# A change to a kernel

A Trainium2 kernel in raw Bass. Each change is traced through the code before it is run; then its result is given, and at the end why.

## The inputs

From the reference program:

~~~python
kernel_name = 'mk_audio_tower_d2_tok_audfeat512_r4_2c2135'
~~~

The reference program's inputs, by name, type and shape:

~~~text
x: float32 [16, 256, 128]
L0_tok_w_compress: float32 [64, 128, 1]
L0_tok_b_compress: float32 [64]
L0_tok_w_main: float32 [64, 64, 3]
L0_tok_b_main: float32 [64]
L0_tok_w_expand: float32 [128, 64, 1]
L0_tok_b_expand: float32 [128]
L0_tok_g_conv_norm: float32 [128]
L0_tok_b_conv_norm: float32 [128]
L0_tok_w_ff1: float32 [64, 128]
L0_tok_b_ff1: float32 [64]
L0_tok_w_ff2: float32 [128, 64]
L0_tok_b_ff2: float32 [128]
L0_tok_g_ff_norm: float32 [128]
L0_tok_b_ff_norm: float32 [128]
L0_attn_mk_w: float32 [128, 128]
L0_attn_mv_w: float32 [128, 128]
L0_attn_ln_g: float32 [128]
L0_attn_ln_b: float32 [128]
L0_attn_in_proj_w: float32 [512, 128]
L0_attn_conv_w: float32 [256, 4]
L0_attn_conv_b: float32 [256]
L0_attn_x_proj_w: float32 [40, 256]
L0_attn_dt_proj_w: float32 [256, 8]
L0_attn_dt_proj_b: float32 [256]
L0_attn_A_log: float32 [256, 16]
L0_attn_D: float32 [256]
L0_attn_out_proj_w: float32 [128, 256]
L0_ffn_router_w: float32 [128, 8]
L0_ffn_router_b: float32 [8]
L0_ffn_gate_up_proj: float32 [8, 128, 512]
L0_ffn_gate_up_proj_bias: float32 [8, 512]
L0_ffn_down_proj: float32 [8, 256, 128]
L0_ffn_down_proj_bias: float32 [8, 128]
L1_attn_ip_w: float32 [128, 128]
L1_attn_ip_b: float32 [128]
L1_attn_fw_ln_g: float32 [2, 128]
L1_attn_fw_ln_b: float32 [2, 128]
L1_attn_fw_slow_w: float32 [2, 1544, 128]
L1_attn_fw_out_w: float32 [2, 128, 512]
L1_attn_ff_ln_g: float32 [128]
L1_attn_ff_ln_b: float32 [128]
L1_attn_ff_w1: float32 [512, 128]
L1_attn_ff_b1: float32 [512]
L1_attn_ff_w2: float32 [128, 512]
L1_attn_ff_b2: float32 [128]
L1_ffn_gate_w: float32 [8, 128]
L1_ffn_w1: float32 [8, 128, 128]
L1_ffn_b1: float32 [8, 128]
L1_ffn_w2: float32 [8, 128, 128]
L1_ffn_b2: float32 [8, 128]
L1_ffn_sw1: float32 [128, 128]
L1_ffn_sb1: float32 [128]
L1_ffn_sw2: float32 [128, 128]
L1_ffn_sb2: float32 [128]
~~~

## The kernel

This version passes the check below. Parts that the changes do not touch are left out, as marked.

~~~python
from contextlib import ExitStack
import numpy as np
import concourse.bass as bass
from concourse import mybir
F32 = mybir.dt.float32
U32 = mybir.dt.uint32
BF16 = mybir.dt.bfloat16
ALU = mybir.AluOpType
ACT = mybir.ActivationFunctionType
AX = mybir.AxisListType.X
B, S, H = 16, 256, 128
L = S - 2
# ... lines 13 to 25 left out
LANES = 2
# ... lines 27 to 510 left out
def mamba(k, xm):
    nc = k.nc
    HV = range(2)
    with ExitStack() as ctx:
# ... lines 515 to 544 left out
        s = {n: sem(n) for n in (
            "conv", "xact", "z", "gate", "bc_sum", "split", "dtr_sum", "dtr", "dt_sum", "abs", "exp",
# ... lines 547 to 569 left out
        def _(pe):
# ... lines 571 to 601 left out
            def dt_half(t, h):
                pe.wait_ge(s["dtr"], t + 1)
                pe.wait_ge(s["split"], 4 * (t + 1))
# ... lines 605 to 619 left out
            def tile(t, u, before, more):
                steps = ahead(t + 1, 1 - u) if more else {}
                done, states = t * NS, t * DS
                def rows(n):
                    if n == 0:
                        pe.wait_ge(s["split"], 4 * (t + 1))
# ... lines 626 to 657 left out
        @block.scalar
        def _(act):
            act.wait_ge(loaded, N_LOADED)
            load_exp_ln(act)
            act.activation(a[:, :, :], a[:, :, :], ACT.Exp).then_inc(a_exp, 1)
            for h in HV:
                act.wait_ge(turned_w, h + 1)
                act.activation(w_tap[:, :, h, :], p[h][:, :].rearrange("p (t d) -> p t d", t=4),
                               ACT.Copy).then_inc(taps, 1)
            act.wait_ge(a_ready, 1)
            def xacts(t, q):
                for h in HV:
                    act.wait_ge(s["conv"], 2 * t + h + 1)
                    act.activation(xact[q][h][:, :], p[h][:, 0:W2], ACT.Silu, bias=vec[:, h, 0:1])\
                        .then_inc(s["xact"], 1)
            def gates(t, q):
                for h in HV:
                    act.wait_ge(s["z"], 2 * t + h + 1)
                    act.activation(gate[q][h][:, :], p[h][:, 0:W2], ACT.Silu).then_inc(s["gate"], 1)
            def keep_rank(t):
                act.wait_ge(s["dtr_sum"], t + 1)
                act.activation(dtr[:, :], p[1][0:DR, 0:W2], ACT.Copy).then_inc(s["dtr"], 1)
            def softplus(t, q):
                for h in HV:
                    act.wait_ge(s["dt_sum"], 2 * t + h + 1)
                    act.wait_ge(s["dt"], 2 * t)
                    act.activation(soft[h][:, :], p[h][:, 0:W2], ACT.Abs, bias=vec[:, h, 1:2])\
                        .then_inc(s["abs"], 1)
                for h in HV:
                    act.wait_ge(s["abs"], 2 * t + h + 1)
                    act.activation(soft[h][:, :], soft[h][:, :], ACT.Exp, scale=-1.0)\
                        .then_inc(s["exp"], 1)
                for h in HV:
                    act.wait_ge(s["exp"], 2 * t + h + 1)
                    act.activation(soft[h][:, :], soft[h][:, :], ACT.Ln, bias=1.0).then_inc(s["log"], 1)
            def ahead(t, q):
                return {8: lambda: (xacts(t, q), gates(t, q), load_exp_ln(act)),
                        11: lambda: keep_rank(t), 13: lambda: softplus(t, q)}
            for f in ahead(0, 0).values():
                f()
            def tile(t, u, before, more):
                steps = ahead(t + 1, 1 - u) if more else {}
                done, states = t * NS, t * DS
                if u == 0:
                    load_exp_ln(act)
                act.wait_ge(s["dt"], 2 * (t + 1))
                for n in range(DS):
                    for h in HV:
                        act.wait_ge(s["scan"], done + 2 * n - 7 + h if n >= 4 else done)
                        act.activation(da[h][n % 4][:, :], dt[u][h][:, :], ACT.Exp,
                                       scale=a[:, h, n:n + 1]).then_inc(s["da"], 1)
                    act.wait_ge(s["c"], states + n + 1)
                    act.wait_ge(s["hc"], done + 2 * (n - 1) if n >= 2 else done)
                    act.activation(c_kept[n % 2][:, :], c_all[n % 2][:, 0:W2], ACT.Copy)\
                        .then_inc(s["c_kept"], 1)
                    if n in steps:
                        steps[n]()
            run(act, tile)
        @block.gpsimd
        def _(pool):
            def tile(t, u, before, more):
                done, states = t * NS, t * DS
                for n in range(DS):
                    pool.wait_ge(s["c_kept"], states + n + 1)
                    for h in HV:
                        m = 2 * n + h
                        pool.wait_ge(s["scan"], done + m + 1)
                        pool.wait_ge(s["y_add"], done + m - 3 if m >= 4 else done)
                        pool.tensor_tensor(hc[m % 4][:, :], state[m % 4][:, :], c_kept[n % 2][:, :],
                                           ALU.mult).then_inc(s["hc"], 1)
            run(pool, tile)
        @block.vector
        def _(dve):
            dve.wait_ge(loaded, N_LOADED)
            for h in HV:
                for tap in range(4):
                    dve.tensor_scalar(scaled_in[:, h, tap, :], w_in[:, h, :], conv[:, h, tap:tap + 1],
                                      None, ALU.mult).then_inc(scaled_w, 1)
            dve.wait_ge(a_exp, 1)
            dve.tensor_scalar(a[:, :, :], a[:, :, :], -1.0, None, ALU.mult).then_inc(a_ready, 1)
# ... lines 738 to 749 stand in the diff
                    dve.tensor_tensor(dt[q][h][:, :], dt[q][h][:, :], soft[h][:, :], ALU.add)\
                        .then_inc(s["dt"], 1)
                for h in HV:
                    dve.wait_ge(s["dt"], 2 * t + h + 1)
# ... lines 754 to 760 stand in the diff
                dve.wait_ge(s["y_add"], (t + 1) * NS)
                for h in HV:
                    dve.scalar_tensor_tensor(y[h][:, :], xact[q][h][:, :], vec[:, h, 2:3],
                                             y_sum[h][:, 0:W2], ALU.mult, ALU.add)\
                        .then_inc(s["y_skip"], 1)
            def gated(t, q):
                for h in HV:
                    dve.wait_ge(s["y_skip"], 2 * t + h + 1)
                    dve.tensor_tensor(y[h][:, :], y[h][:, :], gate[q][h][:, :], ALU.mult)\
                        .then_inc(s["y"], 1)
            def add(t):
                dve.wait_ge(s["out"], t + 1)
                dve.tensor_tensor(k.h[:, cols(t, W2)], p[0][:, 0:W2], k.h[:, cols(t, W2)], ALU.add)\
                    .then_inc(s["added"], 1)
            def tile(t, u, before, more):
                steps = ahead(t + 1, 1 - u) if more else {}
                if before:
                    steps |= {0: lambda: skip(t - 1, 1 - u), 1: lambda: gated(t - 1, 1 - u),
                              3: lambda: add(t - 1)}
                done, states = t * NS, t * DS
                dve.wait_ge(s["dtx"], 2 * (t + 1))
                for n in range(DS):
                    for h in HV:
                        m = 2 * n + h
                        dve.wait_ge(s["b"], states + n + 1)
                        dve.wait_ge(s["scan"], done + m - 1 if m >= 2 else done)
                        dve.tensor_tensor(dbx[m % 2][:, :], b_all[n % 2][:, 0:W2], dtx[u][h][:, :],
                                          ALU.mult).then_inc(s["dbx"], 1)
                        dve.wait_ge(s["dbx"], done + m + 1)
                        dve.wait_ge(s["da"], done + m + 1)
                        dve.wait_ge(s["hc"], done + m - 3 if m >= 4 else done)
                        for b in range(2):
                            at = slice(b * L, (b + 1) * L)
                            ins = dve.tensor_tensor_scan(state[m % 4][:, at], da[h][n % 4][:, at],
                                                         dbx[m % 2][:, at], 0.0, ALU.mult, ALU.add)
                        ins.then_inc(s["scan"], 1)
                    if n in steps:
                        steps[n]()
            run(dve, tile)
            skip(NT - 1, (NT - 1) % 2)
            gated(NT - 1, (NT - 1) % 2)
            add(NT - 1)
def experts0(k):
    router(k, "route0", "router_w", "router_b", scores=False)
    nc = k.nc
    with ExitStack() as ctx:
        def sb(name, shape, dt=F32):
            return ctx.enter_context(nc.sbuf_tensor(f"ex0_{name}", shape, dt))
        def sem(name):
            return k.semaphore(ctx, f"ex0_{name}")
        gate_up, down = sb("gate_up", [H, E, 2 * I0]), sb("down", [H, E, 2, H])
        down_bias, bias = sb("down_bias", [E, H]), sb("bias", [H, E, 4])
        gate_scaled, up_one = sb("gate_scaled", [H, E, 2]), sb("up_one", [H, E, 2])
        sig = [sb(f"sig{n}", [H, W2]) for n in range(2)]
        gelu = [sb(f"gelu{n}", [H, W2]) for n in range(2)]
        inner = [sb(f"inner{n}", [H, W2]) for n in range(2)]
        weighted = [sb(f"weighted{n}", [H, W2]) for n in range(2)]
        psum = lambda n: ctx.enter_context(nc.psum_tensor(f"ex0_{n}", [128, 512], F32))
        gate, up = [psum("gate0"), psum("gate1")], [psum("up0"), psum("up1")]
        weight, total = [psum("weight0"), psum("weight1")], psum("total")
        loaded, ready = sem("loaded"), sem("ready")
        s = {n: sem(n) for n in ("gated", "upped", "spread", "sig", "gelu", "inner", "weighted",
                                 "downed", "added")}
        block = ctx.enter_context(nc.Block())
        halves = [(e, j) for e in range(E) for j in range(2)]
        NHF = len(halves)
        @block.sync
        def _(sp):
            for dst, src in ((gate_up[:, :, :], "gate_up"), (down[:, :, :, :], "down"),
                             (down_bias[:, :], "down_bias"), (bias[:, :, :], "gate_up_bias")):
                sp.dma_start(dst, k.ins[src]).then_inc(loaded, 16)
        @block.tensor
        def _(pe):
            pe.wait_ge(loaded, 64)
            with pe.Fori(0, NT) as t:
                done = t * NHF
                x = k.xn[:, cols(t, W2)]
                def down_half(n):
                    e, j = halves[n]
                    pe.wait_ge(s["weighted"], done + n + 1)
# ... lines 841 to 1043 left out
def fast_weights(k, layer):
    nc = k.nc
    tag = f"fw{layer}"
    NP = NH // 2
# ... lines 1048 to 1050 left out
    with ExitStack() as ctx:
# ... lines 1052 to 1063 left out
        both = lambda name, shape: [per(f"{name}{parity}_", shape) for parity in range(2)]
# ... lines 1065 to 1079 left out
        a_t = [sb(f"a_t{parity}", [128, LANES, 2, NP, 128]) for parity in range(2)]
# ... lines 1081 to 1084 left out
        bank = ctx.enter_context(nc.psum_tensor(f"{tag}_p", [128, 8, 512], F32))
# ... lines 1086 to 1092 left out
        PROJ_K, PROJ_Q, PROJ_V, BETA = (4, 5), (7, 3), (4, 5), 6
# ... lines 1094 to 1096 left out
        s = {n: sem(n) for n in (
# ... lines 1098 to 1100 left out
            "kb_t", "a_sum", "a_t", "qk_sum", "qk_even", "qk_copied", "qk_odd",
# ... lines 1102 to 1119 left out
        def _(sp):
# ... lines 1121 to 1124 left out
            def stage(b, par, prepares, substitutes, finishes):
# ... lines 1126 to 1137 left out
                if prepares:
                    chunks_ready, a_written = b * 2 + 2, b * (16 * NB) + 16 * NB
                    work_out(sp, chunks_ready, a_written)
                    sp.wait_ge(s["a_t"], chunks_ready)
                    for g in range(NB):
                        sp.dma_start(a_dram[g].rearrange("n j i -> j n i"),
                                     a_t[par][rows_of(g), :, :, :, rows_of(g)].rearrange("j u r p i -> j (u r p) i"))\
# ... lines 1145 to 1188 left out
        def _(pe):
# ... lines 1190 to 1193 left out
            def stage(b, par, prepares, substitutes, finishes):
# ... lines 1195 to 1203 left out
                def project(name, u, bk, free, count):
                    if not prepares:
                        return
                    at, n = {"k": (NH * D, NH * D), "q": (0, NH * D), "v": (2 * NH * D, NH * D),
                             "beta": (3 * NH * D, NH)}[name]
                    if name == "k":
                        pe.wait_ge(s["copied"], b + 1)
                    pe.wait_ge(s[free], count)
                    pe.matmul(bank[0:C, bk, u * NH:u * NH + n] if name == "beta" else bank[0:C, bk, 0:n],
                              xs[:, u * C:(u + 1) * C], w[:, at:at + n],
                              start=True, stop=True).then_inc(s["proj_" + name], 1)
# ... lines 1215 to 1234 left out
                def sum_qk(u, part):
                    if not prepares:
                        return
                    if part == 0:
                        settle()
                        if u == 0:
                            pe.wait_ge(s["a_t"], c + 2)
# ... lines 1242 to 1268 left out
                def join(batch, u, g):
                    wanted, parity, upto = batch
                    if not wanted:
                        return
                    settle()
                    pe.wait_ge(s[f"solved{g - 1}"], upto[u])
                    above = slice(0, BLOCK * g)
                    for h in range(NH):
                        mm = pe.matmul(bank[rows_of(g), JOIN, h * D:(h + 1) * D],
                                       a_t[parity][above, u, h % 2, h // 2, rows_of(g)], u_new[u][above, h, :],
                                       start=True, stop=True, tile_position=(0, BLOCK * g))
                    mm.then_inc(s[f"join_sum{g}"], 1)
                def next_state():
                    if not substitutes:
                        return
                    settle()
                    pe.wait_ge(s[f"solved{NB - 1}"], middle[2][0])
                    for h in range(NH):
                        p, r = divmod(h, 2)
                        mm = pe.matmul(bank[half(r), SOLVE, p * D:(p + 1) * D], k_rows[done][0][:, h, :],
                                       u_new[0][:, h, :], start=True, stop=True)
                    mm.then_inc(s["state_sum"], 1)
                def carry():
                    if not substitutes:
                        return
                    settle()
                    pe.wait_ge(s["state"], b)
                    for p in range(NP):
                        for r in range(2):
                            mm = pe.matmul(bank[:, (SOLVE, JOIN)[r], p * D:(p + 1) * D], kb_t[done][1][half(r), p, :],
                                           state[half(r), p, :], start=True, stop=True)
                    mm.then_inc(s["carried_sum"], 1)
                def first_outputs(start, stop):
                    if not substitutes:
                        return
                    if start == 0:
                        settle()
                        pe.wait_ge(s["qk_even"], middle[2][0])
                        pe.wait_ge(s["qk_odd"], middle[2][0])
                        pe.wait_ge(s["out_t"], c - 2)
                    for h in range(start, stop):
                        p, r = divmod(h, 2)
                        mm = pe.matmul(bank[half(r), OUT, p * 128:(p + 1) * 128], u_new[0][:, h, :],
                                       qk[done][0][:, r, p, :], start=True, stop=True)
                    if stop == NH:
                        mm.then_inc(s["out_sum"], 1)
                def second_outputs():
                    if not finishes:
                        return
                    settle()
                    pe.wait_ge(s["qk_even"], final[2][1])
                    pe.wait_ge(s["qk_odd"], final[2][1])
                    pe.wait_ge(s[f"solved{NB - 1}"], final[2][1])
                    pe.wait_ge(s["out_t"], final[2][0])
                    for h in range(NH):
                        p, r = divmod(h, 2)
                        dst = bank[half(r), OUT, p * 128:(p + 1) * 128]
                        pe.matmul(dst, u_new[1][:, h, :], qk[par][1][:, r, p, :], start=True, stop=False)
                        mm = pe.matmul(dst, state[half(r), p, :], q_t[par][1][half(r), p, :],
                                       start=False, stop=True)
                    mm.then_inc(s["out_sum"], 1)
                def project_out():
                    if not finishes:
                        return
                    pe.wait_ge(s["out_t"], final[2][1])
                    for p in range(NP):
                        mm = pe.matmul(bank[:, PROJECT, 0:L], w_out[:, p, :], out_t[:, p, :],
                                       start=p == 0, stop=p == NP - 1)
                    mm.then_inc(s["projected"], 1)
                project("k", 0, PROJ_K[0], "qk_even", c)
                solve(final, 1, 2)
                project("k", 1, PROJ_K[1], "qk_copied", c)
                join(final, 1, 3)
                project("beta", 0, BETA, "q_t", c)
                project("beta", 1, BETA, "q_t", c)
                project("q", 0, PROJ_Q[0], "qk_even", c)
                solve(final, 1, 3)
                project("q", 1, PROJ_Q[1], "qk_copied", c)
                second_outputs()
                project_out()
                turn("kb", 0, kb[0], TURN_KB[0], "kb", "beta_exp", b + 1)
                turn("k", 0, k_rows[par][0], TURN_K[0], "rows_k", "shift_k", c + 1)
                turn("kb", 1, kb[1], TURN_KB[1], "kb", "shift_q", c + 1)
# ... lines 1352 to 1363 stand in the diff
                sum_qk(0, 0)
                join(middle, 0, 3)
                sum_qk(0, 1)
                solve(middle, 0, 3)
                sum_qk(1, 0)
                next_state()
                first_outputs(0, NH // 4)
                carry()
                first_outputs(NH // 4, NH // 2)
                solve(middle, 1, 0)
                first_outputs(NH // 2, NH)
                join(middle, 1, 1)
                sum_qk(1, 1)
                solve(middle, 1, 1)
                join(middle, 1, 2)
            stages(pe, stage)
        @block.scalar
        def _(act):
            load_exp_ln(act)
            def stage(b, par, prepares, substitutes, finishes):
                c = b * 2
                def exp(name, u, rows):
                    if prepares:
                        act.wait_ge(s["shift_" + name], c + u + 1)
                        act.activation(rows[0:C], rows[0:C], ACT.Exp).then_inc(s["exp_" + name], 1)
                def turned(name, u, bk, dst):
                    if prepares:
                        act.wait_ge(s["turn_" + name], c + u + 1)
                        act.activation(dst[:, :, :], pairs(bank[:, bk, :]), ACT.Copy).then_inc(s[name + "_t"], 1)
                def copy_a(u):
                    if prepares:
                        act.wait_ge(s["a_sum"], c + u + 1)
                        act.activation(a_t[par][:, u].rearrange("j r p i -> j r (p i)"),
                                       bank[:, SUM_A[u]:SUM_A[u] + 2, :], ACT.Copy).then_inc(s["a_t"], 1)
                def copy_qk(u):
                    if prepares:
                        act.wait_ge(s["qk_sum"], c + u + 1)
                        act.activation(qk[par][u][:, 1], pairs(bank[:, SUM_QK[u][1], :]), ACT.Copy)\
                            .then_inc(s["qk_copied"], 1)
                def solved(batch, u, g):
                    wanted, upto = batch
                    if wanted:
                        act.wait_ge(s[f"solve_sum{g}"], upto[u])
                        act.activation(u_new[u][rows_of(g)], heads(bank[rows_of(g), SOLVE, :]), ACT.Copy)\
                            .then_inc(s[f"solved{g}"], 1)
                def outputs(u, batches):
                    act.wait_ge(s["out_sum"], batches * 2 + u + 1)
                    act.wait_ge(s["projected"], batches)
                    act.activation(out_t[:, :, u * C:(u + 1) * C], pairs(bank[:, OUT, :])[:, :, 0:C],
                                   ACT.Copy).then_inc(s["out_t"], 1)
                middle = (substitutes, (c - 1, c))
                final = (finishes, (c - 3, c - 2))
                solved(final, 1, 2)
                if prepares:
                    act.wait_ge(s["proj_beta"], c + 2)
                    act.activation(beta[:, :, :, 0], bank[0:C, BETA, 0:LANES * NH].rearrange("p (u h) -> p u h", u=LANES),
                                   ACT.Exp, scale=-1.0).then_inc(s["beta_exp"], 1)
                exp("k", 0, k_rows[par][0])
                solved(final, 1, 3)
                exp("k", 1, k_rows[par][1])
                if finishes:
                    outputs(1, b - 2)
                exp("q", 0, q_rows[0])
                exp("q", 1, q_rows[1])
                turned("kb", 0, TURN_KB[0], kb_t[par][0])
                turned("k", 0, TURN_K[0], k_t[0])
                turned("kb", 1, TURN_KB[1], kb_t[par][1])
                turned("k", 1, TURN_K[1], k_t[1])
                copy_a(0)
                copy_a(1)
                solved(middle, 0, 0)
                turned("q", 0, TURN_Q[0], q_t[par][0])
                solved(middle, 0, 1)
                turned("q", 1, TURN_Q[1], q_t[par][1])
                solved(middle, 0, 2)
                copy_qk(0)
                solved(middle, 0, 3)
                if substitutes:
                    act.wait_ge(s["state_sum"], b)
                    act.activation(state[:, :, :], bank[:, SOLVE, 0:NP * D].rearrange("p (n d) -> p n d", n=NP),
# ... lines 1444 to 1451 left out
        def _(dve):
# ... lines 1453 to 1455 left out
            def stage(b, par, prepares, substitutes, finishes):
# ... lines 1457 to 1479 left out
                def scale_kb(u):
                    if prepares:
                        dve.wait_ge(s["beta"], b + 1)
                        dve.wait_ge(s["recip_k"], c + u + 1)
                        dve.tensor_tensor(kb_scale[u][:, :, :], total["k"][u][:, :, :], beta[:, u], ALU.mult)\
                            .then_inc(s["kb_scale"], 1)
                def right_hand_side(u):
                    if prepares:
                        dve.wait_ge(s["proj_v"], c + u + 1)
                        dve.tensor_tensor(rhs[par][u][0:C], heads(bank[0:C, PROJ_V[u], :]), wide(beta[:, u]), ALU.mult)\
                            .then_inc(s["rhs"], 1)
                middle = (substitutes, done, (c - 1, c))
                final = (finishes, par, (c - 3, c - 2))
                def joined(batch, u, g):
                    wanted, parity, upto = batch
                    if wanted:
                        at = rhs[parity][u][rows_of(g)]
                        dve.wait_ge(s[f"join_sum{g}"], upto[u])
                        dve.tensor_tensor(at, at, heads(bank[rows_of(g), JOIN, :]), ALU.subtract)\
                            .then_inc(s[f"joined{g}"], 1)
                def mask_qk(u):
                    if prepares:
                        dve.wait_ge(s["qk_sum"], c + u + 1)
                        dve.tensor_tensor(qk[par][u][:, 0], pairs(bank[:, SUM_QK[u][0], :]),
                                          lower.to_broadcast([128, NP, 128]), ALU.mult).then_inc(s["qk_even"], 1)
                def invert(batch, start, stop):
                    for j in range(start, stop):
                        shape = [2 * LANES_OF, j // 2 + 1, BLOCK - 1 - j]
                        if j == 0:
                            dve.wait_ge(s["a_in"], batch * 32 + 32)
                            dve.wait_ge(s["unit"], batch + 1)
                        else:
                            dve.wait_ge(inverted[j - 1], batch + 1)
                        below = lane_x[:, 0:shape[1], j + 1:BLOCK]
                        p = lane_p[:, 0:shape[1], 0:shape[2]]
                        dve.tensor_tensor(p, lane_a[:, j:j + 1, j + 1:BLOCK].to_broadcast(shape),
                                          lane_x[:, 0:shape[1], j:j + 1].to_broadcast(shape), ALU.mult)\
                            .then_inc(product[j], 1)
                        dve.wait_ge(product[j], batch + 1)
                        dve.tensor_tensor(below, below, p, ALU.subtract).then_inc(inverted[j], 1)
                def begin(start, stop):
                    if prepares:
                        invert(b, start, stop)
                def go_on(start, stop):
                    if substitutes:
                        invert(b - 1, start, stop)
                maximum("k", 0)
                shift("k", 0)
                joined(final, 1, 3)
                maximum("k", 1)
                shift("k", 1)
                go_on(25, 26)
                if prepares:
                    dve.wait_ge(s["beta_exp"], b + 1)
                    dve.tensor_scalar(beta[:, :, :, :], beta[:, :, :, :], 1.0, None, ALU.add)\
                        .then_inc(s["beta_one"], 1)
                sums("k", 0)
                if prepares:
                    dve.wait_ge(s["beta_one"], b + 1)
                    dve.reciprocal(beta[:, :, :, :], beta[:, :, :, :]).then_inc(s["beta"], 1)
                inverse_sums("k", 0)
                sums("k", 1)
                scale_kb(0)
                inverse_sums("k", 1)
                go_on(26, 27)
                scale_kb(1)
                maximum("q", 0)
                go_on(27, 28)
                shift("q", 0)
                maximum("q", 1)
                go_on(28, 29)
                shift("q", 1)
                go_on(29, BLOCK - 1)
                sums("q", 0)
                sums("q", 1)
                inverse_sums("q", 0)
                inverse_sums("q", 1)
                if finishes:
                    r_at = k.r[:, cols(b - 2, L)]
                    dve.wait_ge(s["projected"], b - 1)
                    dve.tensor_tensor(r_at, bank[:, PROJECT, 0:L], r_at, ALU.add).then_inc(s["added"], 1)
                joined(middle, 0, 1)
                right_hand_side(0)
                begin(0, 2)
                joined(middle, 0, 2)
                right_hand_side(1)
                begin(2, 6)
                joined(middle, 0, 3)
                mask_qk(0)
                begin(6, 17)
                if substitutes:
                    v = rhs[done][1][:, :, :].rearrange("p (n r) d -> p r n d", r=2)
                    dve.wait_ge(s["carried_sum"], b)
                    dve.tensor_tensor(v, v, bank[:, 0:2, 0:NP * D].rearrange("p r (n d) -> p r n d", n=NP),
                                      ALU.subtract).then_inc(s["carried"], 1)
                begin(17, 19)
                joined(middle, 1, 1)
                begin(19, 21)
                mask_qk(1)
                begin(21, 23)
                joined(middle, 1, 2)
                begin(23, 25)
            stages(dve, stage)
            if layer == 1:
                dve.wait_ge(s["added"], B)
                dve.tensor_tensor(k.h[:, :], k.h[:, :], k.r[:, :], ALU.add)
MASK_COLS = 128 + 16 * 32
def delta_masks():
    m = np.zeros((128, MASK_COLS), np.float32)
    m[:, 0:128] = np.arange(128)[:, None] <= np.arange(128)[None, :]
    for odd in range(2):
        m[64 * odd:64 * odd + 64, 128:] = np.eye(32, dtype=np.float32)[odd::2].reshape(-1)
    return m
def experts1(k):
    router(k, "route1", "gate_w", None, scores=True)
    nc = k.nc
    with ExitStack() as ctx:
        def sb(name, shape, dt=F32):
            return ctx.enter_context(nc.sbuf_tensor(f"ex1_{name}", shape, dt))
        def sem(name):
            return k.semaphore(ctx, f"ex1_{name}")
        w1, w2, sw1, sw2 = sb("w1", [H, E, H]), sb("w2", [H, E, H]), sb("sw1", [H, H]), sb("sw2", [H, H])
        b2, vec = sb("b2", [E, H]), sb("vec", [H, E + 2])
        relu = [sb(f"relu{n}", [H, W2]) for n in range(2)]
        weighted = [sb(f"weighted{n}", [H, W2]) for n in range(2)]
        shared = sb("shared", [H, W2])
        psum = lambda n: ctx.enter_context(nc.psum_tensor(f"ex1_{n}", [128, 512], F32))
        hidden, weight = [psum("hidden0"), psum("hidden1")], [psum("weight0"), psum("weight1")]
        hidden_shared, total = psum("hidden_shared"), psum("total")
        loaded = sem("loaded")
        s = {n: sem(n) for n in ("hidden", "spread", "relu", "weighted", "summed", "shared_in",
                                 "shared", "total", "added")}
        block = ctx.enter_context(nc.Block())
        @block.sync
        def _(sp):
            for dst, src in ((w1[:, :, :], "w1"), (w2[:, :, :], "w2"), (sw1[:, :], "sw1"),
                             (sw2[:, :], "sw2"), (b2[:, :], "b2"), (vec[:, :], "ffn1_vec")):
                sp.dma_start(dst, k.ins[src]).then_inc(loaded, 16)
        @block.tensor
        def _(pe):
            pe.wait_ge(loaded, 16 * 6)
            with pe.Fori(0, NT) as t:
                done = t * E
                x = k.xn[:, cols(t, W2)]
                def second(e):
                    pe.wait_ge(s["weighted"], done + e + 1)
                    pe.matmul(total[:, 0:W2], w2[:, e, :], weighted[e % 2][:, :], start=False,
                              stop=False).then_inc(s["summed"], 1)
                pe.wait_ge(s["shared"], t)
                pe.matmul(hidden_shared[:, 0:W2], sw1[:, :], x, start=True, stop=True)\
                    .then_inc(s["shared_in"], 1)
                for e in range(E):
                    if e >= 2:
                        pe.wait_ge(s["relu"], done + e - 1)
                        pe.wait_ge(s["weighted"], done + e - 1)
                    elif e == 0:
                        pe.wait_ge(s["weighted"], done)
                    pe.matmul(hidden[e % 2][:, 0:W2], w1[:, e, :], x, start=True, stop=True)\
                        .then_inc(s["hidden"], 1)
                    pe.matmul(weight[e % 2][:, 0:W2], k.select[:, e:e + 1].to_broadcast([128, 128]),
                              k.wt_parts[:, cols(t, W2)], start=True, stop=True).then_inc(s["spread"], 1)
                    if e == 0:
                        pe.wait_ge(s["added"], t)
                        pe.matmul(total[:, 0:W2], b2[:, :], k.wt[:, cols(t, W2)], start=True, stop=False)
                    else:
                        second(e - 1)
                second(E - 1)
                pe.wait_ge(s["shared"], t + 1)
                pe.matmul(total[:, 0:W2], sw2[:, :], shared[:, :], start=False, stop=True)\
                    .then_inc(s["total"], 1)
        @block.scalar
        def _(act):
            act.wait_ge(loaded, 16 * 6)
            with act.Fori(0, NT) as t:
                done = t * E
                act.wait_ge(s["shared_in"], t + 1)
                act.wait_ge(s["total"], t)
                act.activation(shared[:, :], hidden_shared[:, 0:W2], ACT.Relu, bias=vec[:, E:E + 1])\
                    .then_inc(s["shared"], 1)
                for e in range(E):
                    act.wait_ge(s["hidden"], done + e + 1)
                    if e >= 2:
                        act.wait_ge(s["weighted"], done + e - 1)
                    act.activation(relu[e % 2][:, :], hidden[e % 2][:, 0:W2], ACT.Relu,
                                   bias=vec[:, e:e + 1]).then_inc(s["relu"], 1)
# ... lines 1665 to 1789 left out
~~~

## The check

Each version is built for the chip and then run in the instruction-level simulator with its race detector on. The run must end, and the outputs must be finite and agree with the reference within bounds. A version can fail by a data race, a semaphore race, a deadlock, NaN or inf, wrong values, a read of memory that it has not written, or a refusal by the build. The simulator fills memory that was never written with NaN and refuses most reads of bytes that still belong to an earlier tile.

## Change 1, to the kernel above

~~~diff
--- before.py
+++ after.py
@@ -738,12 +738,11 @@
             def split(t, q):
                 dve.wait_ge(s["bc_sum"], t + 1)
                 split_in_three(dve, bc[q][:, :], p[0][:, 0:W2], rest[:, :], s["split"], 4 * t)
-            def relus(t, q):
+            def steps_of_time(t, q):
                 for h in HV:
                     dve.wait_ge(s["abs"], 2 * t + h + 1)
                     dve.tensor_scalar(dt[q][h][:, :], p[h][:, 0:W2], vec[:, h, 1:2], 0.0,
                                       ALU.add, ALU.max).then_inc(s["relu"], 1)
-            def steps_of_time(t, q):
                 for h in HV:
                     dve.wait_ge(s["relu"], 2 * t + h + 1)
                     dve.wait_ge(s["log"], 2 * t + h + 1)
@@ -754,7 +753,7 @@
                     dve.tensor_tensor(dtx[q][h][:, :], dt[q][h][:, :], xact[q][h][:, :], ALU.mult)\
                         .then_inc(s["dtx"], 1)
             def ahead(t, q):
-                return {11: lambda: split(t, q), 14: lambda: relus(t, q), 15: lambda: steps_of_time(t, q)}
+                return {11: lambda: split(t, q), 15: lambda: steps_of_time(t, q)}
             for f in ahead(0, 0).values():
                 f()
             def skip(t, q):
@@ -1352,12 +1351,12 @@
                 turn("k", 1, k_rows[par][1], TURN_K[1], "rows_k", "shift_k", c + 2)
                 sum_a(0)
                 sum_a(1)
+                project("v", 1, PROJ_V[1], "a_t", c + 1)
+                project("v", 0, PROJ_V[0], "a_t", c + 1)
                 solve(middle, 0, 0)
                 turn("q", 0, q_rows[0], TURN_Q[0], "rows_q", "shift_q", c + 2)
                 join(middle, 0, 1)
-                project("v", 0, PROJ_V[0], "a_t", c + 1)
                 solve(middle, 0, 1)
-                project("v", 1, PROJ_V[1], "a_t", c + 1)
                 join(middle, 0, 2)
                 turn("q", 1, q_rows[1], TURN_Q[1], "rows_q", "a_t", c + 2)
                 solve(middle, 0, 2)
~~~

### Trace

1. The diff, in order.
   - Hunk A (mamba, vector queue): `relus` is folded into `steps_of_time`. Touched are `p[h]`, `dt[q][h]` and semaphores abs, relu, log, dt.
   - Hunk B: the table in `ahead` loses key 14, so the relu work moves from n=14 to n=15.
   - Hunk C (fast_weights, tensor queue): both `project("v", ...)` calls move before `solve(middle, 0, 0)`, with u=1 issued ahead of u=0. Touched are banks `PROJ_V` = (4, 5), `s["a_t"]` and `s["proj_v"]`.

2. Hunk A: are the waits preserved? Each relu still follows `dve.wait_ge(s["abs"], 2 * t + h + 1)`, which orders the vector read of `p[h]` after the scalar Abs read of the same bank. The later add keeps its waits on relu and log. No wait was removed.

3. Does the scalar queue need relu earlier? `softplus` at n=13 waits for `dt_sum`, `dt` at 2t, `abs` and `exp`. With t=1 it needs dt >= 2, already supplied by the initial ahead(0,0). Nothing there names relu, so no cycle arises on that queue.

4. Does a tensor-queue wait on relu stand before the b row of n=15? Those lines (605 to 619 and 626 to 657) are left out, so that point stays undecided. On the vector queue, `dt[q]` is the parity opposite to the running tile's `dt[u]`, so writing it after the scans of n=15 overwrites nothing that the running tile reads. The startup call `for f in ahead(0, 0).values()` still does split, relu, dt, dtx in that order.

5. Hunk C: can moving the calls up deadlock? Both wait for `a_t >= c + 1`. The scalar queue produces it at `copy_a(0)`, whose `a_sum` comes from `sum_a(0)`, issued before the moved calls. The scalar queue reaches `copy_a` before `solved(middle, 0, 0)`, so it does not need the later solve. That closes the cycle question.

6. Are banks 4 and 5 free at the new place? The calls carry the same count, c+1, as before for both lanes, so swapping them leaves the free condition of each bank unchanged. The definition of `SUM_A` is left out, but the wait that guarded each write still guards it.

7. Which increment does each consumer now meet? `project` ends in `.then_inc(s["proj_" + name], 1)`. For stage b=0, c=0:
   - the matmul into bank 5 (u=1) comes first and raises proj_v from 0 to 1;
   - the matmul into bank 4 (u=0) comes second and raises it to 2.
   `right_hand_side(0)` does `dve.wait_ge(s["proj_v"], c + u + 1)`, that is >= 1, then reads `bank[0:C, PROJ_V[u], :]` with u=0, bank 4. The value 1 now proves only that bank 5 is done. The write of bank 4 may still be in flight or not yet started.

8. Does some other wait on the vector queue cover bank 4? The instruction ahead is `joined(middle, 0, 1)`, waiting for `join_sum1`. The join matmul is now issued after both v matmuls, and the Trainium skill's TensorE page states that MATMULs start and complete in program order. In a middle trip, say b=5 with c=10, `join_sum1 >= 9` therefore implies that the bank 4 write has finished, and the read is ordered.

9. What of the first trip? At b=0 `substitutes` refers to batch b-1, which does not exist: its counts would be (c-1, c) = (-1, 0). Both `join` and `joined` return without instructions when it is false. The `finishes` part is absent too. The earlier vector waits concern k and q projections, exps and beta, all of whose producing tensor work precedes the v matmuls. None is a completion of the bank 4 write. The read in `right_hand_side(0)` is left with proj_v >= 1 alone.

10. Lane 1: `right_hand_side(1)` waits for proj_v >= c+2, which comes after both matmuls, so bank 5 is safe. On the last preparing trip, b=15 with c=30, the join of batch 14 covers lane 0 as in step 8.

11. What follows from the b=0 hole? A tensor-engine write and a vector read share bank 4 on the same partitions with no ordering. The PSUM page makes such an overlap a bank collision; an early read would also take the older contents as v. Both matmuls are raised by one in-order queue, so the semaphore itself is consistent; the memory access is what lacks an order.

12. Ranking: hunk A looks harmless on the printed lines, with the unseen tensor waits as its remaining risk. The swapped v projections leave an unordered write and read of bank 4 in the first stage, which the race detector should report before any comparison of values. The forecast is a data race.

Verdict before the run: it fails with a data race (chance of passing: 5 in 100).

### Result

The version failed with a data race.

~~~text
PsumBankConflict: PSUM bank conflict (core 0): DVE READ(fw0_p) and the earlier PE WRITE(fw0_p) both use PSUM bank 4, partitions 0-31, and nothing orders them: the earlier instruction is PE instruction #1465 and engine DVE is only synchronized with PE instructions through #1464.
Prior Instruction I-7345 :  PE Matmult wait:S[fw0_a_t]>=1 out=[dt.float32@fw0_p_set+2048:[[4096, 127], [1, 512]]] in=[dt.float32@fw0_w_set+1024:[[1544, 128], [1, 512]], dt.float32@fw0_xs_set:[[254, 128], [1, 127]]] start_tensor_calc=True stop_tensor_calc=True tile_size=(128, 128) tile_position=(0, 0)  update:S[fw0_proj_v]++1
Current Instruction I-8827 : DVE TensorTensor wait:S[fw0_proj_v]>=1 out=[dt.float32@fw0_rhs0_0_set:[[512, 127], [1, 512]]] in=[dt.float32@fw0_p_set+2048:[[4096, 127], [1, 512]], dt.float32@fw0_beta_set:[[16, 127], [1, 8], [0, 64]]] op=AluOpType.mult  update:S[fw0_rhs]++1
~~~

## Trying a fix

Steps 7, 9 and 11 found this. At b=0, fw0_proj_v>=1 is met by PE #1464, the u=1 product in bank 5. DVE I-8827 is the lane 0 read of bank 4, whose write is PE #1465, I-7345. Lane 0 must be issued first again, at the earlier place.

~~~diff
--- before.py
+++ after.py
@@ -1352,6 +1352,6 @@
                 sum_a(0)
                 sum_a(1)
+                project("v", 0, PROJ_V[0], "a_t", c + 1)
                 project("v", 1, PROJ_V[1], "a_t", c + 1)
-                project("v", 0, PROJ_V[0], "a_t", c + 1)
                 solve(middle, 0, 0)
                 turn("q", 0, q_rows[0], TURN_Q[0], "rows_q", "shift_q", c + 2)
~~~

With lane 0 first, proj_v >= c + 1 proves bank 4 written and c + 2 proves bank 5 written. Both writes keep the a_t count c + 1, which the kernel before the change already relied on at b=0 without a join, and copy_a(0) still depends on no later tensor instruction shown. The remaining risk is the relu move in mamba against left-out tensor waits, or a left-out use of these banks; both look small. Chance of passing: 90 in 100.

The patched version passed the check.

The pass confirms that projecting lane 0 first cures the fault at the earlier place of both calls, so the part of the change that moved them up stays; only their swapped lane order is given up. The merged relu code passed in the same run and was not tested alone. The try guessed at no left-out line beyond naming the tensor waits and bank uses as a risk. The patched version was not run on a chip.

## Why change 1 failed

The deciding rule, from the code, is that a counter shared by compute instructions of one in-order queue, here the tensor queue's matmuls, names a producer only by issue order. Before the change lane 0 was projected first, so the first count of a stage meant that bank 4 was written.

A run on a chip could go wrong too: the Trainium skill's PSUM page says that a tensor write and a vector read on one bank and quadrant at once raise `PSUM_COLLISION`, and that the reader mostly gets wrong data.

The trace in hindsight. The forecast before the first run was right. Step 7 decided it, with step 9 removing the only other cover in the first stage. Step 4 rested on left-out tensor lines; the patched version keeps the merged relu code and passes, which settles that doubt for the simulator. Step 6 rested on the unprinted `SUM_A`; the patched version keeps both calls at the earlier place and passes, which settles that place in lane order for the simulator. Step 10's last trip rests on the unprinted `stages`. Step 8's cover in later stages fits the code, but the failing run stopped at the first stage.

To carry over. When two producers that increment one semaphore are swapped, match each consumer's count to the producer now issued at that position, and repeat the check in the first pipeline stage, where waits of later stages that would cover the gap are absent.
